# A change to a kernel

A Trainium2 kernel in raw Bass. Each change is traced through the code before it is run; then its result is given, and at the end why.

## The inputs

From the reference program:

~~~python
kernel_name = 'mk_metaformer_d2_conv_nchw256_r4_5c0ffc'
~~~

The reference program's inputs, by name, type and shape:

~~~text
x: float32 [4, 64, 56, 56]
L0_conv_conv1_w: float32 [16, 64]
L0_conv_bn_gamma: float32 [16]
L0_conv_bn_beta: float32 [16]
L0_conv_bn_mean: float32 [16]
L0_conv_bn_var: float32 [16]
L0_conv_conv2_w: float32 [196, 16]
L0_conv_conv2_b: float32 [196]
L0_ffn_gate_w: float32 [64, 16]
L0_ffn_gate_b: float32 [16]
L0_ffn_w1: float32 [16, 64, 128]
L0_ffn_w2: float32 [16, 64, 128]
L0_ffn_w3: float32 [16, 128, 64]
L1_conv_S1s: float32 [48, 64, 3, 3]
L1_conv_S2s: float32 [6, 72, 64]
L1_conv_U1s: float32 [6, 8, 64]
L1_conv_U2s: float32 [432, 64, 3, 3]
L1_conv_bias: float32 [64]
L1_ffn_U_i: float32 [64, 64]
L1_ffn_V_i: float32 [64, 64]
L1_ffn_b_i: float32 [64]
L1_ffn_U_f: float32 [64, 64]
L1_ffn_V_f: float32 [64, 64]
L1_ffn_b_f: float32 [64]
L1_ffn_U_c: float32 [64, 64]
L1_ffn_V_c: float32 [64, 64]
L1_ffn_b_c: float32 [64]
L1_ffn_U_o: float32 [64, 64]
L1_ffn_V_o: float32 [64, 64]
L1_ffn_b_o: float32 [64]
~~~

## The kernel

This version passes the check below. Parts that the changes do not touch are left out, as marked.

~~~python
# ... lines 1 to 5 stand in the diff
I32 = mybir.dt.int32
U32 = mybir.dt.uint32
ACT = mybir.ActivationFunctionType
ALU = mybir.AluOpType
AX = mybir.AxisListType
B, C, H, W = 4, 64, 56, 56
Q = B // 2
TOK = Q * W
K7, PAD7 = 7, 3
G, GC, CR = 4, 16, 16
E, HID = 16, 128
# ... lines 17 to 26 left out
LEAD = 4
LAG = 6
XN_ROWS = PAD7 + H + LEAD
N3_TOP = 5
N3_ROWS = N3_TOP + H + 3
X_ROWS = H + LEAD + 1
FIRST = LEAD + 4
# ... lines 34 to 63 stand in the diff
        def sb(name, shape, dt=F32):
            return ctx.enter_context(nc.sbuf_tensor(name, shape, dt))
# ... lines 66 to 69 left out
        X = sb("X", [128, X_ROWS, Q, W])
        XN = sb("XN", [128, XN_ROWS, Q, W + 2 * PAD7])
        N3 = sb("N3", [128, N3_ROWS, Q, W + 2])
        SL = sb("SL", [128, 4, Q, W])
        XC = sb("XC", [128, 4, Q, W])
        SQ = sb("SQ", [128, 4, Q, W])
        VE = sb("VE", [TOK, 4, 2])
        RS_Y = sb("RS_Y", [TOK, 4, 2])
        RSE = sb("RSE", [TOK, 4, 2, C])
        RSB = sb("RSB", [128, 4, Q, W])
        CST = sb("CST", [128, 4])
        XN2 = sb("XN2", [128, TOK])
        XN4 = sb("XN4", [128, TOK])
        XD2 = sb("XD2", [128, 2, TOK], F16)
        XD4 = sb("XD4", [128, 2, TOK], F16)
        X4S = sb("X4S", [128, 2 * TOK], F16)
        RES2A = sb("RES2A", [128, Q, W])
        RES2 = sb("RES2", [128, Q, W])
        RES3A = sb("RES3A", [128, Q, W])
        RES3 = sb("RES3", [128, Q, W])
        RES4A = sb("RES4A", [128, Q, W])
        RES4 = sb("RES4", [128, Q, W])
# ... lines 92 to 107 left out
        RED = sb("RED", [128, TOK], F16)
        ACC = sb("ACC", [128, 4 * TOK])
        PD = sb("PD", [128, 4 * TOK])
        PA = sb("PA", [128, 3 * TOK])
        STG = sb("STG", [128, 2, E, HID])
        WM = sb("WM", [128, 2, 2, E, HID], F16)
        W3 = sb("W3", [128, E, C])
        GW = sb("GW", [128, 2, E])
# ... lines 116 to 118 left out
        DP = sb("DP", [128, TOK], F16)
        DH = sb("DH", [2 * E, TOK], F16)
        XS = sb("XS", [128, 2 * TOK], F16)
        LG = sb("LG", [TOK, 2, E])
# ... lines 123 to 125 left out
        IXF = sb("IXF", [TOK, 2, 8])
        PT = sb("PT", [TOK, 2])
        PW = sb("PW", [TOK, 2, 2])
        DM = sb("DM", [TOK, 2, 2, E])
        IOTI = sb("IOTI", [TOK, E], I32)
        IOT = sb("IOT", [TOK, E])
        SI = sb("SI", [128, EG * 2 * TOK])
        VV = sb("VV", [128, EG * 2 * TOK])
        DBS = sb("DBS", [128, EG * 2 * TOK])
        HD = sb("HD", [128, 2, EG, 2, TOK])
# ... lines 136 to 160 left out
        ID = sb("ID", [128, 128])
        IDUP = sb("IDUP", [128, 2, 2, 128], F16)
        MEAN = sb("MEAN", [128, 128])
        MEAN2 = sb("MEAN2", [128, 2])
        GATES = [pb(f"GATES{k}") for k in range(2)]
        CT = pb("CT")
        TAPB = pb("TAPB")
        H1B = pb("H1B")
        H2B = pb("H2B")
        DB = pb("DB")
        YB = pb("YB")
# ... lines 172 to 175 left out
        REDF = TAPB[64:96, TOK:2 * TOK]
        YE, YC = YB[:, 0:TOK], YB[:, TOK:2 * TOK]
# ... lines 178 to 183 stand in the diff
         wm_hi, wm_lo, lead_mean, lead_xc, lead_sq, lead_var, lead_ve, lead_rs, lead_rsb, lead_rsc, lead_xn) = sems(
            "ld_x ld_rest ld_w ld_inv ld_exp set_pool set_act set_dve set_pe setup_step mean_set rep_set wc_set h_set "
            "wm_hi wm_lo lead_mean lead_xc lead_sq lead_var lead_ve lead_rs lead_rsb lead_rsc lead_xn")
# ... lines 187 to 194 stand in the diff
            "xs_done")
        (h1_done, si_done, h2_done, v_done, db_done, dbs_done, hd_done, hd7_done, w3_done) = expert_sems = sems(
            "h1_done si_done h2_done v_done db_done dbs_done hd_done hd7_done w3_done")
        (conv_done, slot3_done, slot2_done, res4a_done, res4_done) = row_sems = sems(
            "conv_done slot3_done slot2_done res4a_done res4_done")
        (dupx_done, x4_done, pre0_done, pre1_done, gates_done, step_in, o1_done, cell_done,
         t_done, rec_done, hd1_done, hd2_done, h_done, ocopy_done, oadd_done, ostored) = lstm_sems = sems(
            "dupx_done x4_done pre0_done pre1_done gates_done step_in o1_done cell_done "
            "t_done rec_done hd1_done hd2_done h_done ocopy_done oadd_done ostored")
# ... lines 204 to 210 stand in the diff
        ctx.enter_context(nc.allow_non_contiguous_dma(reason="small weights, transposed once"))
# ... lines 212 to 264 left out
        def window(row_j, i, j0, n):
            a = XN[:, row_j + i, :, j0:j0 + W]
            return bass.AP(a.tensor, a.offset, [a.ap[0], [1, n], a.ap[1], a.ap[2]])
# ... lines 268 to 274 stand in the diff
            pool.wait_ge(done, base + 1)
            for k in range(2):
                pool.tensor_tensor(RSE[:, 2 * k:2 * k + 2], RS_Y[:, 2 * k:2 * k + 2].unsqueeze(3).broadcast_to([TOK, 2, 2, C]),
                                   const(CONE, RSE[:, 2 * k:2 * k + 2]), ALU.mult).then_inc(done, 1)
        def out_half(pool, j, half):
            r = j - LAG
            ws = slice(half * HALF, (half + 1) * HALF)
            pool.wait_ge(h_done, 1 + r * W + (half + 1) * HALF)
            pool.wait_ge(ostored, 16 + 32 * r)
            for p in range(2):
                h = HIST[64 * p:64 * p + 64, ws, :].rearrange("z w (q p) -> z p q w", p=2)[:, p]
                pool.tensor_tensor(OUT[64 * p:64 * p + 64, :, ws], h,
                                   CST[64 * p:64 * p + 64, CHALF:CHALF + 1].unsqueeze(1).broadcast_to([64, Q, HALF]),
                                   ALU.mult).then_inc(ocopy_done, 1)
# ... lines 289 to 296 stand in the diff
            rsqrt_spread(pool, rs_step, 1 + RSN * j)
            pool.wait_ge(rsc_done, 1 + j + 1)
            pool.wait_ge(dup_done, 1 + j)
            pool.wait_ge(dupx_done, 1 + j)
# ... lines 301 to 304 left out
            pool.tensor_tensor(XN4[:, :].rearrange("z (q w) -> z q w", q=Q), XC[:, 3], RSB[:, 3], ALU.mult).then_inc(xn4_done, 1)
            x = 1 + XDN * j
            for k, (xd, xn) in enumerate(((XD2, XN2), (XD4, XN4))):
                s = 2 * k + 1
                pool.tensor_tensor(xd[:, 0].rearrange("z (q w) -> z q w", q=Q), XC[:, s], RSB[:, s], ALU.mult).then_inc(xd_step, 1)
# ... lines 310 to 325 stand in the diff
            pool.tensor_copy(RES2A[:, :, :], SL[:, 1]).then_inc(cp_step, 1)
            pool.tensor_copy(RES3A[:, :, :], SL[:, 2]).then_inc(cp_step, 1)
# ... lines 328 to 331 left out
            for xd, xn in ((XD2, XN2), (XD4, XN4)):
                pool.tensor_tensor(xd[:, 1], xn[:, :], xd[:, 0], ALU.subtract).then_inc(xd_step, 1)
            a = 1 + ACN * j
            for k in range(NG):
                if involution and k < NT:
# ... lines 337 to 389 stand in the diff
            pool.memset(W2T[:, :], 0.0).then_inc(set_pool, 1)
            pool.memset(BF[:, :, :], 0.0)
            pool.memset(GW[:, :, :], 0.0).then_inc(set_pool, 1)
# ... lines 393 to 424 left out
            pool.memset(N3[:, :, :, :], 0.0).then_inc(set_pool, 1)
            pool.wait_ge(lead_rsc, 2)
            pool.wait_ge(set_dve, 1)
# ... lines 428 to 498 stand in the diff
        def act_row(act, j, involution, lstm, experts, pre):
            for t in range(W):
# ... lines 501 to 513 left out
        def _(act):
# ... lines 515 to 536 left out
            with rows(act, LAG, H) as j:
                act_row(act, j, True, True, True, True)
# ... lines 539 to 585 stand in the diff
                        .then_inc(slot2_done, 1)
# ... lines 587 to 641 stand in the diff
            for t in range(W):
                if lstm:
# ... lines 644 to 773 left out
        def prefill(pe, c, k):
# ... lines 775 to 777 left out
            d, g = divmod(k - 3, 3)
# ... lines 779 to 792 stand in the diff
            for m in range(a, b):
                last = pe.matmul(TAPB[:, m * TOK:(m + 1) * TOK], WT[:, i * K7 + j0 + m].rearrange("z p g c -> z (p g c)"),
                                 RED[:, :], start=(m == 0), stop=True, skip_group_check=True)
            return last
# ... lines 797 to 807 left out
        def duplicate(pe, bank, xd):
            for p in range(2):
                for d in range(2):
                    last = pe.matmul(bank[:, p * TOK:(p + 1) * TOK], IDUP[:, d, p, :], xd[:, d, :],
# ... lines 812 to 868 stand in the diff
                    if k == 0:
                        pe.wait_ge(step_in, 1 + 2 * (j - LAG) * W)
# ... lines 871 to 898 stand in the diff
                        last = pe.matmul(DB[:, (2 * m + p) * TOK:(2 * m + p + 1) * TOK], SEL[:, p, EG * k + m, :], DP[:, :],
# ... lines 900 to 906 stand in the diff
                    if k == PRODUCTS - 1:
# ... lines 908 to 920 stand in the diff
                            pe.wait_ge(res4a_done, 1 + j + 1)
                        last = expert_out(pe, k, m, k == 0 and m == 0 and not pre)
# ... lines 923 to 952 stand in the diff
                    duplicate(pe, GATES[0], XD4).then_inc(dupx_done, 1)
# ... lines 954 to 966 left out
        def _(pe):
            pe.wait_ge(mean_set, 1)
            pe.wait_ge(ld_x, 16 * N_X)
# ... lines 970 to 979 stand in the diff
            pe.matmul(DB[0:96, 256:258], REP[0:CR, 0:96], BNS[:, :], start=True, stop=True, skip_group_check=True)
# ... lines 981 to 994 left out
            for k in range(9):
                bank, a = (H1B, C * k) if k < 8 else (H2B, 0)
# ... lines 997 to 1028 left out
~~~

## The check

Each version is built for the chip and then run in the instruction-level simulator with its race detector on. The run must end, and the outputs must be finite and agree with the reference within bounds. A version can fail by a data race, a semaphore race, a deadlock, NaN or inf, wrong values, a read of memory that it has not written, or a refusal by the build. The simulator fills memory that was never written with NaN and refuses most reads of bytes that still belong to an earlier tile.

## Change 1, to the kernel above

~~~diff
--- before.py
+++ after.py
@@ -1,5 +1,6 @@
 import concourse.bass as bass
 from concourse import mybir
+from collections import namedtuple
 from contextlib import ExitStack
 F32 = mybir.dt.float32
 F16 = mybir.dt.float16
@@ -34,30 +35,40 @@
 EG = 2
 NG = E // EG
 NT = K7
-MEAN_AT, XC_AT, SQ_AT, VAR_AT, VE_AT, RSB_AT, RSC_AT = (0, 1), (1, 2), 3, (4, 5), 6, (10, 11), 12
-CONV1_AT, RELU_AT, RED_AT = 2, (4, 5), 7
-EX0, EXP = 12, 5
-H1_AT = [EX0 + EXP * k for k in range(NG)]
-SI_AT = [s + 1 for s in H1_AT]
-H2_AT = [s + 1 for s in H1_AT]
-DB_AT = [s + 2 for s in H1_AT]
-VV_AT = [(s + 2, s + 3) for s in H1_AT]
-DBS_AT = [s + 4 for s in H1_AT[:-1]] + [H1_AT[-1] + 3]
-W3_AT = [(s + 8, s + 9) for s in H1_AT[:-1]] + [(H1_AT[-1] + 5, H1_AT[-1] + 6)]
-TAPA_AT = [s + 3 for s in H1_AT[:NT]]
-TAPD_AT = [(s + 4, s + 5) for s in H1_AT[:NT]]
-PROD_AT = [(s + 4, s + 5) for s in H1_AT[:NT]]
-CONV_AT = [2, 6, 7, 14, 19, 24, 29, 34, 39]
-LOGIT_AT, LG_AT, MAX_AT, IDX_AT, NM_AT, TANH_AT, PW_AT = 16, 18, 23, 28, 24, 27, 29
-GAT_AT, IXF_AT, DM_AT, DT_AT, DP_AT, DPLO_AT = 0, 3, ((4, 5), (6, 8)), (8, 9), 10, 11
-DUPX_AT, X4_AT = 44, 47
-DUP_AT, XS_AT = 54, 55
-OUT3_AT, OUT2_AT = 54, 53
+Places = namedtuple("Places", """MEAN MEAN_ORDER XC SQ VAR VE RSB RSC CONV1 RELU RED H1 SI H2 DB VV DBS HD W3 TAPA PA TAPD PROD CONV
+LOGIT LG MAX IDX NM TANH PW GAT IXF DM DT DP DPLO DUPX X4 DUP XS OUT3 OUT2 PRE0""")
+def main_places():
+    s = [12 + 5 * k for k in range(NG)]
+    return Places(
+        MEAN=(0, 1), MEAN_ORDER=(0, 1), XC=(1, 2), SQ=3, VAR=(4, 5), VE=6, RSB=(10, 11), RSC=12,
+        CONV1=2, RELU=(4, 5), RED=7,
+        H1=s, SI=[t + 1 for t in s], H2=[t + 1 for t in s], DB=[t + 2 for t in s], VV=[(t + 2, t + 3) for t in s],
+        DBS=[t + 4 for t in s[:-1]] + [s[-1] + 3], HD=[],
+        W3=[(t + 8, t + 9) for t in s[:-1]] + [(s[-1] + 5, s[-1] + 6)],
+        TAPA=[t + 3 for t in s[:NT]], PA=[], TAPD=[(t + 4, t + 5) for t in s[:NT]], PROD=[(t + 4, t + 5) for t in s[:NT]],
+        CONV=[2, 6, 7, 14, 19, 24, 29, 34, 39],
+        LOGIT=16, LG=18, MAX=23, IDX=28, NM=24, TANH=27, PW=29,
+        GAT=0, IXF=3, DM=((4, 5), (6, 8)), DT=(8, 9), DP=10, DPLO=11, DUPX=44, X4=47, DUP=54, XS=55, OUT3=54, OUT2=53,
+        PRE0={51: (0, 1, 2), 52: (3, 4), 53: (5, 6), 54: (7, 8)})
+def head_places():
+    s = [12 + 5 * k for k in range(NG)]
+    return Places(
+        MEAN=(2, 6), MEAN_ORDER=(1, 0), XC=(4, 7), SQ=8, VAR=(15, 15), VE=16, RSB=(27, 27), RSC=28,
+        CONV1=0, RELU=(1, 1), RED=2,
+        H1=[3] + [t + 2 for t in s[:-1]], SI=[4] + [t + 3 for t in s[:-1]], H2=[7] + [t + 3 for t in s[:-1]],
+        DB=s, VV=[(t + 1, t + 1) for t in s], DBS=[], HD=[t + 3 for t in s],
+        W3=[(t + 5, t + 6) for t in s[:-1]] + [(s[-1] + 5, s[-1] + 5)],
+        TAPA=[5] + [t + 4 for t in s[:NT - 1]], PA=[6] + s[1:NT], TAPD=[(t + 1, t + 1) for t in s[:NT]],
+        PROD=[(t + 2, t + 2) for t in s[:NT]],
+        CONV=[13, 15, 20, 25, 30, 35, 42, 45, 48],
+        LOGIT=41, LG=46, MAX=47, IDX=49, NM=48, TANH=50, PW=51,
+        GAT=0, IXF=0, DM=((0, 0), (0, 0)), DT=(1, 1), DP=2, DPLO=3, DUPX=50, X4=51, DUP=53, XS=54, OUT3=54, OUT2=54,
+        PRE0={55: tuple(range(9))})
 OUT_FREE_AT = (13, 48)
 PRODUCTS = 3 + 2 * 3
 PRE1_AT = {3: (0, 1, 2, 3, 4), 6: (5, 6, 7, 8)}
-PRE0_AT = {51: (0, 1, 2), 52: (3, 4), 53: (5, 6), 54: (7, 8)}
 SLOT = (2, 0, 1)
+MAIN, HEAD = main_places(), head_places()
 def build_program(nc, x, conv1_w, bn_gamma, bn_beta, bn_mean, bn_var, conv2_w, conv2_b, gate_w, gate_b,
                   w1, w2, w3, S1s, S2s, U1s, U2s, conv_bias, U_i, V_i, b_i, U_c, V_c, b_c, U_o, V_o, b_o, out):
     with ExitStack() as ctx:
@@ -178,6 +189,16 @@
         LOGITS = YB[0:TOK, 2 * TOK:2 * TOK + 2 * E]
         DT = TAPB[0:2 * E, 0:TOK]
         X4D = GATES[0][:, 0:2 * TOK]
+        def means(lstm):
+            return ((H1B, H2B) if lstm else GATES)
+        def variance(lstm):
+            return H2B[0:TOK, 0:8] if lstm else CT[0:TOK, 128:136]
+        def spread(lstm):
+            return DB if lstm else GATES[1]
+        def logits(lstm):
+            return LOGITS if lstm else CT[0:TOK, 144:144 + 2 * E]
+        def dispatch(lstm):
+            return DT if lstm else YB[0:2 * E, 256:256 + TOK]
         def sems(names):
             return [sem(n) for n in names.split()]
         (ld_x, ld_rest, ld_w, ld_inv, ld_exp, set_pool, set_act, set_dve, set_pe, setup_step, mean_set, rep_set, wc_set, h_set,
@@ -187,8 +208,8 @@
         (mean_done, xc_done, sq_done, var_done, ve_done, rs_step, rsb_done, rsc_done, xn_done, xn4_done, xd_step, cp_ready, cp_step) = \
             norm_sems = sems(
             "mean_done xc_done sq_done var_done ve_done rs_step rsb_done rsc_done xn_done xn4_done xd_step cp_ready cp_step")
-        (conv1_done, relu_done, redlo_done, tapa_done, cpa_done, tapd_done, prod_done, acc_step, slot1_done) = inv_sems = sems(
-            "conv1_done relu_done redlo_done tapa_done cpa_done tapd_done prod_done acc_step slot1_done")
+        (conv1_done, relu_done, redlo_done, tapa_done, cpa_done, pa_done, tapd_done, prod_done, acc_step, slot1_done) = inv_sems = sems(
+            "conv1_done relu_done redlo_done tapa_done cpa_done pa_done tapd_done prod_done acc_step slot1_done")
         (logit_done, gat_ready, gat_step, nm_done, tanh_done, pw_done, ixf_done, dm_done, dT_done, dp_step, dup_done,
          xs_done) = gate_sems = sems(
             "logit_done gat_ready gat_step nm_done tanh_done pw_done ixf_done dm_done dT_done dp_step dup_done "
@@ -204,7 +225,7 @@
         counted = norm_sems + inv_sems + gate_sems + expert_sems + row_sems + lstm_sems
         E_SKIP, C_SKIP = 2, 4
         left_out = {h1_done: E_SKIP * NG, si_done: E_SKIP * NG, h2_done: E_SKIP * NG, v_done: E_SKIP * NG * 2,
-                    db_done: E_SKIP * NG, dbs_done: E_SKIP * NG, hd_done: E_SKIP * NG, hd7_done: E_SKIP, w3_done: E_SKIP * NG,
+                    db_done: E_SKIP * NG, dbs_done: LAG * NG, cpa_done: LAG * NT, hd_done: E_SKIP * NG, hd7_done: E_SKIP, w3_done: E_SKIP * NG,
                     conv_done: C_SKIP, slot3_done: C_SKIP, dupx_done: C_SKIP, x4_done: C_SKIP,
                     pre0_done: C_SKIP}
         N_X = 2 * Q
@@ -268,7 +289,7 @@
         RSN = 3
         CPN = 4
         XDN = 4
-        ACN = 3 * NT + 1
+        ACN = 2 * NT + 1
         GAT = 3
         def rsqrt_spread(pool, done, base):
             pool.tensor_tensor(RS_Y[:, :, :], VE[:, :, :], const(CMHALF, VE[:, :, :]), ALU.pow).then_inc(done, 1)
@@ -289,8 +310,70 @@
             pool.wait_ge(ocopy_done, 1 + 4 * r + 2 * half + 2)
             pool.tensor_tensor(OUT[:, :, ws], OUT[:, :, ws], RES4[:, :, ws], ALU.add).then_inc(oadd_done, 1)
         def acc(k):
-            return 3 * k - 1 if k else 0
-        def pool_row(pool, j, involution, lstm, experts):
+            return 2 * k - 1 if k else 0
+        def accumulate(pool, j, k):
+            a = 1 + ACN * j + acc(k)
+            pool.wait_ge(pa_done, 1 + NT * j + k + 1)
+            if k == 0:
+                pool.wait_ge(prod_done, 1 + 2 * NT * j + 2)
+            else:
+                pool.wait_ge(acc_step, a)
+            pool.tensor_tensor(ACC[:, 0:3 * TOK], ACC[:, 0:3 * TOK], PA[:, :], ALU.add).then_inc(acc_step, 1)
+            if k:
+                pool.wait_ge(prod_done, 1 + 2 * NT * j + 2 * k + 2)
+                pool.wait_ge(acc_step, a + 1)
+                pool.tensor_tensor(ACC[:, :], ACC[:, :], PD[:, :], ALU.add).then_inc(acc_step, 1)
+        def slot1(pool, j):
+            n = 1 + ACN * j + 2 * NT - 1
+            pool.wait_ge(acc_step, n)
+            pool.tensor_tensor(ACC[:, 0:2 * TOK], ACC[:, 0:2 * TOK], ACC[:, 2 * TOK:4 * TOK], ALU.add).then_inc(acc_step, 1)
+            pool.wait_ge(acc_step, n + 1)
+            pool.tensor_tensor(ACC[:, 0:TOK], ACC[:, 0:TOK], ACC[:, TOK:2 * TOK], ALU.add).then_inc(acc_step, 1)
+            pool.wait_ge(acc_step, n + 2)
+            pool.wait_ge(cp_step, 1 + CPN * j + 4)
+            pool.tensor_tensor(SL[:, 1], ACC[:, 0:TOK].rearrange("z (q w) -> z q w", q=Q), X[:, j, :, :],
+                               ALU.add).then_inc(slot1_done, 1)
+        def pool_head_row(pool, j):
+            pool.wait_ge(slot1_done, 1 + j)
+            pool.wait_ge(slot2_done, 1 + j)
+            pool.wait_ge(slot3_done, 1 + j)
+            pool.wait_ge(cp_step, 1 + CPN * j)
+            pool.sem_inc(cp_ready, 1)
+            pool.tensor_copy(RES2[:, :, :], RES2A[:, :, :]).then_inc(cp_step, 1)
+            pool.tensor_copy(RES3[:, :, :], RES3A[:, :, :]).then_inc(cp_step, 1)
+            pool.wait_ge(cp_step, 1 + CPN * j + 2)
+            pool.sem_inc(cp_ready, 1)
+            pool.tensor_copy(RES4A[:, :, :], SL[:, 3]).then_inc(res4a_done, 1)
+            pool.tensor_copy(RES2A[:, :, :], SL[:, 1]).then_inc(cp_step, 1)
+            pool.tensor_copy(RES3A[:, :, :], SL[:, 2]).then_inc(cp_step, 1)
+            accumulate(pool, j, 0)
+            accumulate(pool, j, 1)
+            pool.wait_ge(ve_done, 1 + 2 * j + 2)
+            pool.wait_ge(rsb_done, 1 + j)
+            pool.wait_ge(rs_step, 1 + RSN * j)
+            rsqrt_spread(pool, rs_step, 1 + RSN * j)
+            accumulate(pool, j, 2)
+            pool.tensor_copy(SL[:, 0], X[:, j + (LEAD + 1), :, :])
+            accumulate(pool, j, 3)
+            pool.wait_ge(rsc_done, 1 + j + 1)
+            pool.wait_ge(dup_done, 1 + j)
+            pool.wait_ge(dupx_done, 1 + j)
+            pool.tensor_tensor(XN[:, j + (LEAD + PAD7), :, PAD7:PAD7 + W], XC[:, 0], RSB[:, 0], ALU.mult)
+            pool.tensor_tensor(XN2[:, :].rearrange("z (q w) -> z q w", q=Q), XC[:, 1], RSB[:, 1], ALU.mult)
+            pool.tensor_tensor(N3[:, j + (N3_TOP - 3), :, 1:1 + W], XC[:, 2], RSB[:, 2], ALU.mult).then_inc(xn_done, 1)
+            pool.tensor_tensor(XN4[:, :].rearrange("z (q w) -> z q w", q=Q), XC[:, 3], RSB[:, 3], ALU.mult).then_inc(xn4_done, 1)
+            accumulate(pool, j, 4)
+            for k, xd in enumerate((XD2, XD4)):
+                pool.tensor_tensor(xd[:, 0].rearrange("z (q w) -> z q w", q=Q), XC[:, 2 * k + 1], RSB[:, 2 * k + 1],
+                                   ALU.mult).then_inc(xd_step, 1)
+            accumulate(pool, j, 5)
+            pool.wait_ge(xn4_done, 1 + j + 1)
+            pool.wait_ge(xd_step, 1 + XDN * j + 2)
+            for xd, xn in ((XD2, XN2), (XD4, XN4)):
+                pool.tensor_tensor(xd[:, 1], xn[:, :], xd[:, 0], ALU.subtract).then_inc(xd_step, 1)
+            accumulate(pool, j, 6)
+            slot1(pool, j)
+        def pool_row(pool, j, involution):
             pool.wait_ge(ve_done, 1 + 2 * j + 2)
             pool.wait_ge(rsb_done, 1 + j)
             pool.wait_ge(rs_step, 1 + RSN * j)
@@ -310,16 +393,13 @@
             pool.wait_ge(slot2_done, 1 + j)
             pool.wait_ge(slot3_done, 1 + j)
             pool.wait_ge(cp_step, 1 + CPN * j)
-            if lstm:
-                pool.wait_ge(res4a_done, 1 + j)
-                pool.wait_ge(oadd_done, 1 + 2 * (j - LAG))
+            pool.wait_ge(res4a_done, 1 + j)
+            pool.wait_ge(oadd_done, 1 + 2 * (j - LAG))
             pool.sem_inc(cp_ready, 1)
-            if lstm:
-                pool.tensor_copy(RES4[:, :, :], RES4A[:, :, :]).then_inc(res4_done, 1)
+            pool.tensor_copy(RES4[:, :, :], RES4A[:, :, :]).then_inc(res4_done, 1)
             pool.tensor_copy(RES2[:, :, :], RES2A[:, :, :]).then_inc(cp_step, 1)
             pool.tensor_copy(RES3[:, :, :], RES3A[:, :, :]).then_inc(cp_step, 1)
-            if lstm:
-                pool.wait_ge(res4_done, 1 + j - LAG + 1)
+            pool.wait_ge(res4_done, 1 + j - LAG + 1)
             pool.wait_ge(cp_step, 1 + CPN * j + 2)
             pool.sem_inc(cp_ready, 1)
             pool.tensor_copy(RES4A[:, :, :], SL[:, 3]).then_inc(res4a_done, 1)
@@ -337,53 +417,35 @@
                     pool.wait_ge(cpa_done, 1 + NT * j + k + 1)
                     pool.tensor_tensor(PA[:, :].rearrange("z (k q w) -> z k q w", k=3, q=Q),
                                        PA[:, :].rearrange("z (k q w) -> z k q w", k=3, q=Q), window(j, k, 4, 3),
-                                       ALU.mult).then_inc(acc_step, 1)
-                if experts:
-                    pool.wait_ge(v_done, 1 + 2 * NG * j + 2 * k + (2 if k < NG - 1 else 1))
-                    pool.wait_ge(dbs_done, 1 + NG * j + k + 1)
-                    pool.wait_ge(w3_done, NG * j + k)
-                    if k < NG - 1:
-                        pool.tensor_tensor(HD[:, k % 2].rearrange("z e p n -> z (e p n)"), VV[:, :], DBS[:, :],
-                                           ALU.mult).then_inc(hd_done, 1)
-                    else:
-                        for m, done in enumerate((hd7_done, hd_done)):
-                            s = slice(2 * TOK * m, 2 * TOK * (m + 1))
-                            if m:
-                                pool.wait_ge(v_done, 1 + 2 * NG * j + 2 * k + 2)
-                            pool.tensor_tensor(HD[:, k % 2, m].rearrange("z p n -> z (p n)"), VV[:, s], DBS[:, s],
-                                               ALU.mult).then_inc(done, 1)
+                                       ALU.mult).then_inc(pa_done, 1)
+                pool.wait_ge(v_done, 1 + 2 * NG * j + 2 * k + (2 if k < NG - 1 else 1))
+                pool.wait_ge(dbs_done, 1 + NG * j + k + 1)
+                pool.wait_ge(w3_done, NG * j + k)
+                if k < NG - 1:
+                    pool.tensor_tensor(HD[:, k % 2].rearrange("z e p n -> z (e p n)"), VV[:, :], DBS[:, :],
+                                       ALU.mult).then_inc(hd_done, 1)
+                else:
+                    for m, done in enumerate((hd7_done, hd_done)):
+                        s = slice(2 * TOK * m, 2 * TOK * (m + 1))
+                        if m:
+                            pool.wait_ge(v_done, 1 + 2 * NG * j + 2 * k + 2)
+                        pool.tensor_tensor(HD[:, k % 2, m].rearrange("z p n -> z (p n)"), VV[:, s], DBS[:, s],
+                                           ALU.mult).then_inc(done, 1)
                 if involution and k < NT:
-                    n = acc(k)
-                    if k == 0:
-                        pool.wait_ge(prod_done, 1 + 2 * NT * j + 2)
-                    pool.wait_ge(acc_step, a + n + 1)
-                    pool.tensor_tensor(ACC[:, 0:3 * TOK], ACC[:, 0:3 * TOK], PA[:, :], ALU.add).then_inc(acc_step, 1)
-                    if k:
-                        pool.wait_ge(prod_done, 1 + 2 * NT * j + 2 * k + 2)
-                        pool.wait_ge(acc_step, a + n + 2)
-                        pool.tensor_tensor(ACC[:, :], ACC[:, :], PD[:, :], ALU.add).then_inc(acc_step, 1)
-                if lstm and k == 3:
+                    accumulate(pool, j, k)
+                if k == 3:
                     if involution:
                         pool.wait_ge(acc_step, a + acc(k + 1))
                     pool.wait_ge(hd_done, 1 + NG * j + k + 1)
                     out_half(pool, j, 0)
             if involution:
-                n = a + 3 * NT - 1
-                pool.wait_ge(acc_step, n)
-                pool.tensor_tensor(ACC[:, 0:2 * TOK], ACC[:, 0:2 * TOK], ACC[:, 2 * TOK:4 * TOK], ALU.add).then_inc(acc_step, 1)
-                pool.wait_ge(acc_step, n + 1)
-                pool.tensor_tensor(ACC[:, 0:TOK], ACC[:, 0:TOK], ACC[:, TOK:2 * TOK], ALU.add).then_inc(acc_step, 1)
-                pool.wait_ge(acc_step, n + 2)
-                pool.wait_ge(cp_step, 1 + CPN * j + 4)
-                pool.tensor_tensor(SL[:, 1], ACC[:, 0:TOK].rearrange("z (q w) -> z q w", q=Q), X[:, j, :, :],
-                                   ALU.add).then_inc(slot1_done, 1)
+                slot1(pool, j)
             else:
                 pool.wait_ge(cp_step, 1 + CPN * j + 4)
                 pool.tensor_tensor(SL[:, 1], CST[:, CZERO:CZERO + 1].unsqueeze(1).broadcast_to([128, Q, W]),
                                    CST[:, CZERO:CZERO + 1].unsqueeze(1).broadcast_to([128, Q, W]), ALU.mult).then_inc(slot1_done, 1)
-            if lstm:
-                pool.wait_ge(slot1_done, 1 + j + 1)
-                out_half(pool, j, 1)
+            pool.wait_ge(slot1_done, 1 + j + 1)
+            out_half(pool, j, 1)
         @block.gpsimd
         def _(pool):
             pool.memset(W1C[:, :, :, :], 0.0).then_inc(set_pool, 1)
@@ -428,71 +490,73 @@
             for i in range(LEAD):
                 pool.tensor_tensor(XN[:, i + PAD7, :, PAD7:PAD7 + W], XC[:, i], RSB[:, i], ALU.mult).then_inc(lead_xn, 1)
             with rows(pool, 0, 2) as j:
-                pool_row(pool, j, True, False, False)
+                pool_head_row(pool, j)
             pool.wait_ge(ld_rest, 16 * N_X)
             with rows(pool, 2, LAG) as j:
-                pool_row(pool, j, True, False, True)
+                pool_head_row(pool, j)
             with rows(pool, LAG, H) as j:
-                pool_row(pool, j, True, True, True)
+                pool_row(pool, j, True)
             with rows(pool, H, H + LAG) as j:
-                pool_row(pool, j, False, True, True)
+                pool_row(pool, j, False)
         def act_fill(act, j, t, involution, lstm, experts, pre):
-            if t == SQ_AT:
+            P = MAIN if lstm else HEAD
+            if t == P.SQ:
                 act.wait_ge(xc_done, 1 + 2 * j + 2)
                 act.activation(SQ[:, :, :, :], XC[:, :, :, :], ACT.Square).then_inc(sq_done, 1)
-            if t == VE_AT:
+            if t == P.VE:
                 act.wait_ge(var_done, 1 + j + 1)
                 act.wait_ge(rs_step, 1 + RSN * j)
-                vb = H2B[0:TOK, 0:8].rearrange("z (s p) -> z s p", s=4)
+                vb = variance(lstm).rearrange("z (s p) -> z s p", s=4)
                 for k, eps in ((0, LN_C_EPS), (1, LN_T_EPS)):
                     act.activation(VE[:, k:4:2], vb[:, k:4:2], ACT.Copy, bias=eps).then_inc(ve_done, 1)
-            if t == RSC_AT:
+            if t == P.RSC:
                 act.wait_ge(rsb_done, 1 + j + 1)
                 act.wait_ge(xn4_done, 1 + j)
-                act.activation(RSB[:, :, :, :].rearrange("z s q w -> z (s q w)"), DB[:, 0:4 * TOK], ACT.Copy).then_inc(rsc_done, 1)
+                act.activation(RSB[:, :, :, :].rearrange("z s q w -> z (s q w)"), spread(lstm)[:, 0:4 * TOK], ACT.Copy)\
+                    .then_inc(rsc_done, 1)
             if involution:
-                if t == RELU_AT[0]:
+                if t == P.RELU[0]:
                     act.wait_ge(conv1_done, 1 + j + 1)
                     act.wait_ge(redlo_done, 1 + j)
                     act.activation(RED[0:96, :], TAPB[0:96, 0:TOK], ACT.Relu, scale=BN[0:96, 0:1], bias=BN[0:96, 1:2])\
                         .then_inc(relu_done, 1)
-                if t == RELU_AT[1]:
+                if t == P.RELU[1]:
                     act.activation(REDF, TAPB[64:96, 0:TOK], ACT.Relu, scale=BN[64:96, 0:1], bias=BN[64:96, 1:2])\
                         .then_inc(relu_done, 1)
-                if t in TAPA_AT:
-                    k = TAPA_AT.index(t)
+                if lstm and t in P.TAPA:
+                    k = P.TAPA.index(t)
                     act.wait_ge(tapa_done, 1 + NT * j + k + 1)
-                    act.wait_ge(acc_step, 1 + ACN * j + (acc(k - 1) + 2 if k else 0))
+                    act.wait_ge(acc_step, 1 + ACN * j + (acc(k - 1) + 1 if k else 0))
                     act.activation(PA[:, :], TAPB[:, 0:3 * TOK], ACT.Copy).then_inc(cpa_done, 1)
-            if t == NM_AT:
+            if t == P.NM:
                 act.wait_ge(gat_step, 1 + GAT * j + 2)
                 act.activation(NMX[:, :], MX[:, :, 1], ACT.Copy, scale=-0.5).then_inc(nm_done, 1)
-            if t == TANH_AT:
+            if t == P.TANH:
                 act.wait_ge(nm_done, 1 + j + 1)
                 for p in range(2):
                     act.activation(PT[:, p:p + 1], MX[:, p, 0:1], ACT.Tanh, scale=0.5, bias=NMX[:, p:p + 1]).then_inc(tanh_done, 1)
-            if t == PW_AT:
+            if t == P.PW:
                 act.wait_ge(tanh_done, 1 + 2 * j + 2)
                 act.wait_ge(dm_done, 1 + 2 * j + 2)
                 for m, v in ((0, 0.5), (1, -0.5)):
                     act.activation(PW[:, :, m], PT[:, :], ACT.Copy, scale=v, bias=0.5).then_inc(pw_done, 1)
-            if t == DP_AT:
+            if t == P.DP:
                 act.wait_ge(dT_done, 1 + j + 1)
                 for dst in (DP, DH):
-                    act.activation(dst[0:2 * E, :], DT, ACT.Copy).then_inc(dp_step, 1)
-            if t == XS_AT:
+                    act.activation(dst[0:2 * E, :], dispatch(lstm), ACT.Copy).then_inc(dp_step, 1)
+            if t == P.XS:
                 act.wait_ge(dup_done, 1 + j + 1)
                 act.activation(XS[:, :], H1B[:, 0:2 * TOK], ACT.Copy).then_inc(xs_done, 1)
-            if pre and t == X4_AT:
+            if pre and t == P.X4:
                 act.wait_ge(dupx_done, 1 + j + 1)
                 act.activation(X4S[:, :], X4D[:, :], ACT.Copy).then_inc(x4_done, 1)
-            if experts and t in SI_AT:
-                k = SI_AT.index(t)
+            if experts and t in P.SI:
+                k = P.SI.index(t)
                 act.wait_ge(h1_done, 1 + NG * j + k + 1)
                 act.wait_ge(v_done, 1 + 2 * NG * j + 2 * k)
                 act.activation(SI[:, :], H1B[:, 0:EG * 2 * TOK], ACT.Silu, scale=1 / WSCALE).then_inc(si_done, 1)
-            if experts and t in DBS_AT:
-                k = DBS_AT.index(t)
+            if experts and lstm and t in P.DBS:
+                k = P.DBS.index(t)
                 act.wait_ge(db_done, 1 + NG * j + k + 1)
                 act.wait_ge(hd_done, 1 + NG * j + k)
                 act.activation(DBS[:, :], DB[:, 0:EG * 2 * TOK], ACT.Copy).then_inc(dbs_done, 1)
@@ -539,47 +603,67 @@
             with rows(act, H, H + LAG) as j:
                 act_row(act, j, False, True, True, True)
         def dve_fill(dve, j, t, involution, lstm, experts, pre):
-            for k in range(2):
-                if t == XC_AT[k]:
+            P = MAIN if lstm else HEAD
+            for n, k in enumerate(P.MEAN_ORDER):
+                if t == P.XC[n]:
                     s = slice(2 * k, 2 * k + 2)
-                    dve.wait_ge(mean_done, 1 + 2 * j + k + 1)
+                    dve.wait_ge(mean_done, 1 + 2 * j + n + 1)
                     dve.tensor_tensor(XC[:, s].rearrange("z s q w -> z (s q w)"), SL[:, s].rearrange("z s q w -> z (s q w)"),
-                                      (H1B, H2B)[k][:, 0:2 * TOK], ALU.subtract).then_inc(xc_done, 1)
-            if involution and t == RED_AT:
+                                      means(lstm)[k][:, 0:2 * TOK], ALU.subtract).then_inc(xc_done, 1)
+            if involution and t == P.RED:
                 dve.wait_ge(relu_done, 1 + 2 * j + 2)
                 dve.tensor_tensor(RED[64:96, :], REDF, RED[64:96, :], ALU.subtract).then_inc(redlo_done, 1)
+            if t in P.PA:
+                k = P.PA.index(t)
+                dve.wait_ge(tapa_done, 1 + NT * j + k + 1)
+                dve.wait_ge(acc_step, 1 + ACN * j + (acc(k - 1) + 1 if k else 0))
+                dve.tensor_tensor(PA[:, :].rearrange("z (k q w) -> z k q w", k=3, q=Q),
+                                  TAPB[:, 0:3 * TOK].rearrange("z (k q w) -> z k q w", k=3, q=Q), window(j, k, 4, 3),
+                                  ALU.mult).then_inc(pa_done, 1)
             if experts:
                 for h in range(2):
-                    if t in [v[h] for v in VV_AT]:
-                        k = [v[h] for v in VV_AT].index(t)
+                    if t in [v[h] for v in P.VV]:
+                        k = [v[h] for v in P.VV].index(t)
                         s = slice(2 * TOK * h, 2 * TOK * (h + 1))
                         if h == 0:
                             dve.wait_ge(db_done, 1 + NG * j + k + 1)
                         dve.tensor_tensor(VV[:, s], SI[:, s], H2B[:, s], ALU.mult).then_inc(v_done, 1)
             if involution:
                 for h in range(2):
-                    if t in [v[h] for v in PROD_AT]:
-                        k = [v[h] for v in PROD_AT].index(t)
+                    if t in [v[h] for v in P.PROD]:
+                        k = [v[h] for v in P.PROD].index(t)
                         s = slice(2 * TOK * h, 2 * TOK * (h + 1))
                         dve.wait_ge(tapd_done, 1 + 2 * NT * j + 2 * k + h + 1)
                         dve.tensor_tensor((PD if k else ACC)[:, s].rearrange("z (k q w) -> z k q w", k=2, q=Q),
                                           TAPB[:, s].rearrange("z (k q w) -> z k q w", k=2, q=Q), window(j, k, 2 * h, 2),
                                           ALU.mult).then_inc(prod_done, 1)
-            gating(dve, j, t)
-            if t == DPLO_AT:
+            if experts and t in P.HD:
+                k = P.HD.index(t)
+                dve.wait_ge(v_done, 1 + 2 * NG * j + 2 * k + 2)
+                dve.wait_ge(w3_done, NG * j + k)
+                if k < NG - 1:
+                    dve.tensor_tensor(HD[:, k % 2].rearrange("z e p n -> z (e p n)"), VV[:, :], DB[:, 0:EG * 2 * TOK],
+                                      ALU.mult).then_inc(hd_done, 1)
+                else:
+                    for m, done in enumerate((hd7_done, hd_done)):
+                        s = slice(2 * TOK * m, 2 * TOK * (m + 1))
+                        dve.tensor_tensor(HD[:, k % 2, m].rearrange("z p n -> z (p n)"), VV[:, s], DB[:, s],
+                                          ALU.mult).then_inc(done, 1)
+            gating(dve, j, t, P, lstm)
+            if t == P.DPLO:
                 dve.wait_ge(dp_step, 1 + 3 * j + 2)
-                dve.tensor_tensor(DP[32:64, :], DT, DH[:, :], ALU.subtract).then_inc(dp_step, 1)
+                dve.tensor_tensor(DP[32:64, :], dispatch(lstm), DH[:, :], ALU.subtract).then_inc(dp_step, 1)
             if lstm and t == OUT_FREE_AT[0]:
                 dve.wait_ge(ocopy_done, 1 + 4 * (j - LAG))
                 dve.sem_inc(gat_ready, 1)
             if lstm and t == OUT_FREE_AT[1]:
                 dve.wait_ge(ocopy_done, 1 + 4 * (j - LAG) + 2)
                 dve.sem_inc(gat_ready, 1)
-            if pre and t == OUT3_AT:
+            if pre and t == P.OUT3:
                 dve.wait_ge(w3_done, 1 + NG * (j + 1))
                 dve.scalar_tensor_tensor(out=SL[:, 3], in0=YC.rearrange("z (q w) -> z q w", q=Q), scalar=CB[:, 0:1],
                                          in1=RES3[:, :, :], op0=ALU.add, op1=ALU.add).then_inc(slot3_done, 1)
-            if t == OUT2_AT:
+            if t == P.OUT2:
                 if experts:
                     dve.wait_ge(w3_done, 1 + NG * (j + 1))
                     dve.tensor_tensor(SL[:, 2], RES2[:, :, :], YE.rearrange("z (q w) -> z q w", q=Q), ALU.add)\
@@ -587,55 +671,58 @@
                 else:
                     dve.wait_ge(cp_step, 1 + CPN * j + 4)
                     dve.tensor_copy(SL[:, 2], RES2[:, :, :]).then_inc(slot2_done, 1)
-        def gating(dve, j, t):
+        def gating(dve, j, t, P, lstm):
             a = 1 + GAT * j
-            if t == GAT_AT:
+            if t == P.GAT:
                 dve.wait_ge(pw_done, 1 + 2 * j)
                 dve.wait_ge(dT_done, 1 + j)
                 dve.wait_ge(gat_step, a)
                 dve.sem_inc(gat_ready, 1)
-            if t == IXF_AT:
+            if t == P.IXF:
                 dve.tensor_copy(IXF[:, :, 0:2], IX[:, :, 0:2]).then_inc(ixf_done, 1)
             for p in range(2):
                 for m in range(2):
-                    if t == DM_AT[p][m]:
+                    if t == P.DM[p][m]:
                         if p == 0 and m == 0:
                             dve.wait_ge(ixf_done, 1 + j + 1)
                         last = dve.tensor_scalar(DM[:, m, p, :], IOT[:, :], IXF[:, p, m:m + 1], PW[:, p, m:m + 1],
                                                  ALU.is_equal, ALU.mult)
                         if p == 1:
                             last.then_inc(dm_done, 1)
-            if t == LG_AT:
+            if t == P.LG:
                 dve.wait_ge(logit_done, 1 + j + 1)
                 dve.tensor_tensor(LG[:, :, :].rearrange("z p e -> z (p e)"), GBB[:, :, :].rearrange("z p e -> z (p e)"),
-                                  LOGITS, ALU.add).then_inc(gat_step, 1)
-            if t == MAX_AT:
+                                  logits(lstm), ALU.add).then_inc(gat_step, 1)
+            if t == P.MAX:
                 dve.wait_ge(gat_step, a + 1)
                 dve.wait_ge(tanh_done, 1 + 2 * j)
                 dve.sem_inc(gat_ready, 1)
                 for p in range(2):
                     last = dve.max(MX[:, p, :], LG[:, p, :])
                 last.then_inc(gat_step, 1)
-            if t == IDX_AT:
+            if t == P.IDX:
                 dve.wait_ge(gat_step, a + 2)
                 dve.sem_inc(gat_ready, 1)
                 for p in range(2):
                     last = dve.max_index(IX[:, p, :], MX[:, p, :], LG[:, p, :])
                 last.then_inc(gat_step, 1)
         def fill_registers(dve, j, t, involution, lstm, experts):
-            if lstm and t < W - 1:
+            P = MAIN if lstm else HEAD
+            if not lstm:
+                return
+            if t < W - 1:
                 n = (j - LAG) * W + t + 1
                 dve.to_reg(1 + n + 1)
                 dve.to_reg(1 + 2 * n + 2)
-            if t == DM_AT[0][0]:
+            if t == P.DM[0][0]:
                 dve.to_reg(1 + j + 1)
-            if t == RED_AT:
+            if t == P.RED:
                 dve.to_reg(1 + 2 * j + 2)
             for k in range(NG):
-                if experts and t == VV_AT[k][0]:
+                if experts and t == P.VV[k][0]:
                     dve.to_reg(1 + NG * j + k + 1)
-                if involution and k < NT and t in PROD_AT[k]:
-                    h = PROD_AT[k].index(t)
+                if involution and k < NT and t in P.PROD[k]:
+                    h = P.PROD[k].index(t)
                     dve.to_reg(1 + 2 * NT * j + 2 * k + h + 1)
                     dve.to_reg(window(j, k, 2 * h, 2).offset)
         def dve_row(dve, j, involution, lstm, experts, pre):
@@ -779,14 +866,14 @@
             xs = X4S[:, :].rearrange("z (p q w) -> z p q w", p=2, q=Q)[:, :, :, c * HALF:(c + 1) * HALF]
             return pe.matmul(GATES[c][:, SLOT[g] * TOK:(SLOT[g] + 1) * TOK].rearrange("z (q p t) -> z p q t", q=Q, p=2),
                              UX[:, d, g].rearrange("z m c -> z (m c)"), xs, start=False, stop=False, skip_group_check=True)
-        def variances(pe, a, b):
+        def variances(pe, bank, a, b):
             for k in range(a, b):
-                last = pe.matmul(H2B[0:TOK, 2 * k:2 * k + 2], SQ[:, k].rearrange("z q w -> z (q w)"), MEAN2[:, :],
+                last = pe.matmul(bank[:, 2 * k:2 * k + 2], SQ[:, k].rearrange("z q w -> z (q w)"), MEAN2[:, :],
                                  start=True, stop=True, skip_group_check=True)
             return last
-        def spread_rs(pe, a, b):
+        def spread_rs(pe, bank, a, b):
             for k in range(a, b):
-                last = pe.matmul(DB[:, k * TOK:(k + 1) * TOK], RSE[:, k].rearrange("z p c -> z (p c)"),
+                last = pe.matmul(bank[:, k * TOK:(k + 1) * TOK], RSE[:, k].rearrange("z p c -> z (p c)"),
                                  ID[0:TOK, 0:TOK], start=True, stop=True, skip_group_check=True)
             return last
         def taps(pe, i, j0, a, b):
@@ -812,57 +899,65 @@
                                      start=(p == 0 and d == 0), stop=(d == 1), skip_group_check=True)
             return last
         def pe_fill(pe, j, t, involution, lstm, experts, pre):
-            for k in range(2):
-                if t == MEAN_AT[k]:
-                    if k == 0:
-                        pe.wait_ge(slot1_done, 1 + j)
+            P = MAIN if lstm else HEAD
+            for n, k in enumerate(P.MEAN_ORDER):
+                if t == P.MEAN[n]:
+                    if n == 0:
                         pe.wait_ge(xs_done, 1 + j)
                         pe.wait_ge(xn4_done, 1 + j)
                         pe.wait_ge(sq_done, 1 + j)
+                    if k == 0:
+                        pe.wait_ge(slot1_done, 1 + j)
+                        if not lstm:
+                            pe.wait_ge(x4_done, 1 + j)
                     else:
                         pe.wait_ge(slot2_done, 1 + j)
                         pe.wait_ge(slot3_done, 1 + j)
-                    pe.matmul((H1B, H2B)[k][:, 0:2 * TOK], MEAN[:, :], SL[:, 2 * k:2 * k + 2].rearrange("z s q w -> z (s q w)"),
+                    pe.matmul(means(lstm)[k][:, 0:2 * TOK], MEAN[:, :], SL[:, 2 * k:2 * k + 2].rearrange("z s q w -> z (s q w)"),
                               start=True, stop=True, skip_group_check=True).then_inc(mean_done, 1)
             if involution:
-                if t == CONV1_AT:
+                if t == P.CONV1:
                     pe.wait_ge(prod_done, 1 + 2 * NT * j)
                     pe.matmul(TAPB[0:96, 0:TOK], W1C[:, :, :, :].rearrange("z r p o -> z (r p o)"),
                               XN[:, j + PAD7, :, PAD7:PAD7 + W], start=True, stop=True).then_inc(conv1_done, 1)
-                if t in TAPA_AT:
-                    k = TAPA_AT.index(t)
+                if t in P.TAPA:
+                    k = P.TAPA.index(t)
                     if k == 0:
                         pe.wait_ge(redlo_done, 1 + j + 1)
-                        pe.wait_ge(dp_step, 1 + 3 * j + 3)
+                        if lstm:
+                            pe.wait_ge(dp_step, 1 + 3 * j + 3)
                     else:
                         pe.wait_ge(prod_done, 1 + 2 * NT * j + 2 * k)
                     taps(pe, k, 4, 0, 3).then_inc(tapa_done, 1)
-                if t in [v[0] for v in TAPD_AT]:
-                    k = [v[0] for v in TAPD_AT].index(t)
-                    pe.wait_ge(cpa_done, 1 + NT * j + k + 1)
+                if t in [v[0] for v in P.TAPD]:
+                    k = [v[0] for v in P.TAPD].index(t)
+                    pe.wait_ge(cpa_done if lstm else pa_done, 1 + NT * j + k + 1)
                     if k > 1:
-                        pe.wait_ge(acc_step, 1 + ACN * j + acc(k - 1) + 3)
+                        pe.wait_ge(acc_step, 1 + ACN * j + acc(k - 1) + 2)
                     taps(pe, k, 0, 0, 3).then_inc(tapd_done, 1)
+                    if not lstm:
+                        taps(pe, k, 0, 3, 4).then_inc(tapd_done, 1)
             for k in range(2):
-                if t == VAR_AT[k]:
+                if t == P.VAR[k]:
                     if k == 0:
                         pe.wait_ge(sq_done, 1 + j + 1)
-                    last = variances(pe, 2 * k, 2 * k + 2)
+                    last = variances(pe, variance(lstm), 2 * k, 2 * k + 2)
                     if k == 1:
                         last.then_inc(var_done, 1)
             for k in range(2):
-                if t == RSB_AT[k]:
+                if t == P.RSB[k]:
                     if k == 0:
                         pe.wait_ge(rs_step, 1 + RSN * j + 3)
-                        pe.wait_ge(dbs_done, 1 + NG * j)
-                    last = spread_rs(pe, 2 * k, 2 * k + 2)
+                        if lstm:
+                            pe.wait_ge(dbs_done, 1 + NG * j)
+                    last = spread_rs(pe, spread(lstm), 2 * k, 2 * k + 2)
                     if k == 1:
                         last.then_inc(rsb_done, 1)
-            if t == LOGIT_AT:
+            if t == P.LOGIT:
                 pe.wait_ge(xn_done, 1 + j + 1)
                 if not pre:
                     pe.wait_ge(slot2_done, 1 + j)
-                pe.matmul(LOGITS, XN2[:, :], GW[:, :, :].rearrange("z p e -> z (p e)"), start=not pre, stop=True,
+                pe.matmul(logits(lstm), XN2[:, :], GW[:, :, :].rearrange("z p e -> z (p e)"), start=not lstm or not pre, stop=True,
                           skip_group_check=True).then_inc(logit_done, 1)
             if lstm:
                 for k in PRE1_AT.get(t, ()):
@@ -871,28 +966,29 @@
                     last = prefill(pe, 1, k)
                     if k == PRODUCTS - 1:
                         last.then_inc(pre1_done, 1)
-            if experts and t in H1_AT:
-                k = H1_AT.index(t)
+            if experts and t in P.H1:
+                k = P.H1.index(t)
                 pe.wait_ge(si_done, 1 + NG * j + k)
-                if k == 0:
+                if k == 0 and lstm:
                     pe.wait_ge(xc_done, 1 + 2 * j + 2)
                 expert_in(pe, H1B, 0, k).then_inc(h1_done, 1)
-            if involution and t in [v[1] for v in TAPD_AT]:
-                k = [v[1] for v in TAPD_AT].index(t)
+            if involution and lstm and t in [v[1] for v in P.TAPD]:
+                k = [v[1] for v in P.TAPD].index(t)
                 pe.wait_ge(prod_done, 1 + 2 * NT * j + 2 * k + 1)
                 taps(pe, k, 0, 3, 4).then_inc(tapd_done, 1)
-            if experts and t in H2_AT:
-                k = H2_AT.index(t)
-                if k == 0:
+            if experts and t in P.H2:
+                k = P.H2.index(t)
+                if k == 0 and lstm:
                     pe.wait_ge(ve_done, 1 + 2 * j + 2)
                 pe.wait_ge(v_done, 1 + 2 * NG * j + 2 * k)
                 expert_in(pe, H2B, 1, k).then_inc(h2_done, 1)
-            if experts and t in DB_AT:
-                k = DB_AT.index(t)
+            if experts and t in P.DB:
+                k = P.DB.index(t)
                 pe.wait_ge(hd_done, 1 + NG * j + k)
                 pe.wait_ge(si_done, 1 + NG * j + k + 1)
                 if k == 0:
-                    pe.wait_ge(rsc_done, 1 + j + 1)
+                    if lstm:
+                        pe.wait_ge(rsc_done, 1 + j + 1)
                     pe.wait_ge(dp_step, 1 + 3 * j + 3)
                 for m in range(EG):
                     for p in range(2):
@@ -900,7 +996,7 @@
                                          start=(m == 0 and p == 0), stop=True, skip_group_check=True)
                 last.then_inc(db_done, 1)
             if pre:
-                for k in PRE0_AT.get(t, ()):
+                for k in P.PRE0.get(t, ()):
                     if k == 0:
                         pe.wait_ge(x4_done, 1 + j + 1)
                     last = prefill(pe, 0, k)
@@ -908,13 +1004,13 @@
                         last.then_inc(pre0_done, 1)
             if experts:
                 for m in range(EG):
-                    if t in [v[m] for v in W3_AT]:
-                        k = [v[m] for v in W3_AT].index(t)
+                    if t in [v[m] for v in P.W3]:
+                        k = [v[m] for v in P.W3].index(t)
                         if m == 0 and k < NG - 1:
                             pe.wait_ge(hd_done, 1 + NG * j + k + 1)
                         if k == NG - 1:
                             pe.wait_ge((hd7_done, hd_done)[m], (1 + j + 1, 1 + NG * (j + 1))[m])
-                        if m == 0 and k == 0:
+                        if m == 0 and k == 0 and lstm:
                             pe.wait_ge(gat_step, 1 + GAT * j + 1)
                         if m == 1 and k == NG - 1:
                             pe.wait_ge(cp_step, 1 + CPN * j + 4)
@@ -923,30 +1019,30 @@
                         if m == EG - 1:
                             last.then_inc(w3_done, 1)
             for k in range(9):
-                if pre and t == CONV_AT[k]:
+                if pre and t == P.CONV[k]:
                     di, dj = divmod(k, 3)
-                    if k and CONV_AT[k - 1] <= LG_AT < CONV_AT[k]:
+                    if lstm and k and P.CONV[k - 1] <= P.LG < P.CONV[k]:
                         pe.wait_ge(gat_step, 1 + GAT * j + 1)
                     last = pe.matmul(YC, WC[:, k, :], N3[:, j + (N3_TOP - 5 + di), :, dj:dj + W],
                                      start=(k == 0), stop=(k == 8), skip_group_check=True)
                     if k == 8:
                         last.then_inc(conv_done, 1)
             for m in range(2):
-                if t == DT_AT[m]:
+                if t == P.DT[m]:
                     pe.wait_ge(dm_done, 1 + 2 * j + m + 1)
-                    if involution and m == 0:
+                    if involution and lstm and m == 0:
                         pe.wait_ge(redlo_done, 1 + j + 1)
-                    last = pe.matmul(DT, DM[:, m].rearrange("z p e -> z (p e)"), ID[0:TOK, 0:TOK], start=(m == 0),
+                    last = pe.matmul(dispatch(lstm), DM[:, m].rearrange("z p e -> z (p e)"), ID[0:TOK, 0:TOK], start=(m == 0),
                                      stop=(m == 1), skip_group_check=True)
                     if m == 1:
                         last.then_inc(dT_done, 1)
-            if t == DUP_AT:
+            if t == P.DUP:
                 if experts:
                     pe.wait_ge(si_done, 1 + NG * (j + 1))
                 pe.wait_ge(xd_step, 1 + 4 * j + 4)
                 duplicate(pe, H1B, XD2).then_inc(dup_done, 1)
             if pre:
-                if t == DUPX_AT:
+                if t == P.DUPX:
                     pe.wait_ge(xd_step, 1 + 4 * j + 4)
                     if lstm:
                         pe.wait_ge(step_in, 1 + 2 * ((j - LAG) * W + HALF))
@@ -970,10 +1066,10 @@
             pe.matmul(H1B[:, 0:4 * TOK], MEAN[:, :], X[:, 0:LEAD].rearrange("z s q w -> z (s q w)"), start=True, stop=True)\
                 .then_inc(lead_mean, 1)
             pe.wait_ge(lead_sq, 1)
-            variances(pe, 0, LEAD).then_inc(lead_var, 1)
+            variances(pe, variance(True), 0, LEAD).then_inc(lead_var, 1)
             pe.wait_ge(set_pool, 6)
             pe.wait_ge(lead_rs, RSN)
-            spread_rs(pe, 0, LEAD).then_inc(lead_rsb, 1)
+            spread_rs(pe, spread(True), 0, LEAD).then_inc(lead_rsb, 1)
             pe.wait_ge(rep_set, 1)
             pe.wait_ge(lead_rsc, 2)
             pe.matmul(DB[:, 0:G * K7 * K7], REP[:, :], W2T[:, :], start=True, stop=True, skip_group_check=True)
~~~

### Trace

**1. Hunk inventory.**
- Constants become `Places`: MAIN keeps the old timings, and HEAD is a new schedule for rows 0 to 5.
- New helpers: `means` (GATES in head), `variance` (CT 128:136), `spread` (GATES[1]), `logits` (CT 144:176), `dispatch` (YB 256:368).
- A new semaphore `pa_done`; `ACN` goes from 3*NT+1 to 2*NT+1; `left_out` changes for `dbs_done` and `cpa_done`.
- Pool: `accumulate`, `slot1`, `pool_head_row`; `pool_row` loses its `lstm`/`experts` branches.
- ACT: the PA copy and the DBS copy are main-only; new banks for VE, RSC and DP.
- DVE: PA and HD products read PSUM directly in head; the order of the means is swapped.
- PE: new banks, waits made conditional on `lstm`, and the fourth tap merged into TAPD in head.
- Preamble: the variance and spread calls take a bank.

**2. Do the new accumulator counts agree?** `accumulate` adds one `acc_step` for k=0 and two for k=1..6, which is 13. `slot1` adds two, giving 15 = 2*7+1. `acc(k)` = 2k-1, so k=1 starts at 1 and k=6 at 11, and `n = 1 + ACN*j + 13` is where `slot1` begins. ACT's `acc(k-1) + 1` names the PA add of k-1 (k=1 gives 1). PE's `acc(k-1) + 2` names the PD add of k-1 (k=2 gives 3). In main, `a + acc(4)` = a+7 is the state after k=3. All consistent.

**3. Are the skipped increments replaced?** `dbs_done` receives nothing in six head rows and `left_out` holds LAG*NG = 48. Main's row 6 waits `1 + NG*6` = 49. `cpa_done` likewise: 42, and row 6 waits 42+k+2. `pa_done` gets 7 per row from DVE in head and from Pool in main, rows 0 to 55.

**4. Mean banks.** PE at t=2 writes GATES[1]. Its last reader is ACT's RSC in row j-1, and `pe.wait_ge(xn4_done, 1 + j)` follows RSC through Pool's `rsc_done` wait. At t=6 GATES[0] is written after `x4_done >= 1+j`; in rows 0 to 4 that is met by the initial 1+4, and in row 5 it needs row 4's X4. DUPX at t=50 overwrites GATES[0] after `xd_step`, hence after XC was computed. Row 4's prefill is overwritten in row 5 and then produced again by row 5's PRE0 at t=55.

**5. Dispatch in YB.** Columns 256 to 368 lie clear of YE, YC and LOGITS. At t=1 PE writes YB. Could DVE still read YB in OUT2 or OUT3 of row j-1? PE waits `dm_done`, incremented by a row-j DVE instruction queued behind them; the Trainium skill states that VectorE's queue is strict FIFO. DPLO reads YB at t=3, and the next PE write there in expert rows (conv t=13, W3 t=17) follows DB at t=12, which waits `dp_step, 1 + 3 * j + 3`. In rows 0 and 1 the next writer is the next row's dispatch, again behind `dm_done`.

**6. Deadlock search.** Pool needs `ve_done` (ACT t=16, var t=15, sq t=8) between accumulate 1 and 2. PE's TAPD k=3 (t=28) needs accumulate 2, and RSB at t=27 needs only the rsqrt before it. TAPD k=5 (t=38) needs accumulate 4, which sits behind `rsc_done` (ACT t=28, after RSB t=27). DUP at t=53 needs XD after accumulate 5, which needs the k=5 products from t=39. No cycle appears in the printed lines.

**7. SBUF reuse in head.** SL[:,0] is overwritten after `ve_done`, which follows both XC subtractions. DVE's `PROD` k=0 writes ACC; could `slot1` of row j-1 still read it? PE's mean at t=6 waits `slot1_done, 1 + j`, before TAPD k=0 at t=13. Convolution taps di=2 read N3 row j+2 at t=42, 45 and 48, after LOGIT's `xn_done` wait at t=41. DVE's HD products wait `v_done` and `w3_done`, and the next VV write waits `db_done`, behind PE's `hd_done` wait at DB. These close.

**8. TAPB at the start of a head row.** Conv1 at t=0 waits for the previous row's `prod_done`. RELU and RED follow in turn, and TAPA k=0 waits `redlo_done`. TAPA k≥1 waits `prod_done, 1 + 2*NT*j + 2*k`, so both products of k-1 have left the bank. TAPD waits `pa_done`, so DVE's PA read has finished.

**9. The fourth tap.** In head, PE issues:
`taps(pe, k, 0, 0, 3).then_inc(tapd_done, 1)` and directly after it `taps(pe, k, 0, 3, 4).then_inc(tapd_done, 1)`.
The first writes TAPB columns 0:336, the second 336:448. DVE's products are shared code: `dve.wait_ge(tapd_done, 1 + 2 * NT * j + 2 * k + h + 1)`, reading `TAPB[:, s]`.

Row 0, k=1: the value before TAPD is 1+2 = 3. After tap m=2 it is 4. The h=0 product waits for 1+2+0+1 = 4, so it may read columns 0:224 while m=3 is still writing 336:448. Does anything else hold either side? In main the fourth tap has its own slot with `pe.wait_ge(prod_done, 1 + 2 * NT * j + 2 * k + 1)`, and the change makes that block `involution and lstm`. In head PE has no wait between the two tap calls, and DVE's h=0 wait asks only for the first increment.

**10. Does that count as a conflict?** The bytes differ, but TAPB is one 2 KiB bank: 448 fp32 columns are 1792 bytes, over the same partitions. The Trainium skill's PSUM page says a TensorE write and a VectorE read on one bank and quadrant collide even at disjoint columns, and that the hardware neither arbitrates nor stalls. The printed code guards this case elsewhere: conv into YC waits `gat_step` around LG's read of other columns of YB.

**11. Is DVE late enough by chance?** For row 0, k=0, DVE may still be in XC when m=3 ends. For k=1, experts is off: after PA k=1 (t=17) DVE's next printed fill work is PROD at t=19, so it is already waiting on `tapd_done` when m=2 completes. PE runs m=3 straight on. Nothing orders the two, and timing favours overlap. It recurs for later k and in all six head rows.

**12. Remaining places.** HD reads only DB from PSUM, and DB's next write waits `hd_done`. Logits in CT use `start=True`; LG reads them at t=46, and W3's last wait on `hd_done` (DVE t=50) puts row 6's PE behind it. The preamble calls keep the old banks. The remaining lines of `act_row`, `dve_row` and PE's row body are left out.

**13. Weighing.** Counts, skipped increments and the new banks hold in the printed lines. The one fault is the head's fourth tap, which writes bank TAPB unordered with DVE's first product. It is met in row 0, before any output. Forecast: the race detector reports a PSUM bank conflict between PE and DVE on TAPB.

Verdict before the run: it fails with a data race (chance of passing: 13 in 100).

### Result

The version failed with a data race.

~~~text
PsumBankConflict: PSUM bank conflict (core 0): DVE READ(TAPB) and the earlier PE WRITE(TAPB) both use PSUM bank 3, partitions 0-31, and nothing orders them: the earlier instruction is PE instruction #24 and engine DVE is only synchronized with PE instructions through #23.
Prior Instruction I-6894 :  PE Matmult out=[dt.float32@TAPB_set+336:[[512, 128], [1, 112]]] in=[dt.float16@RED_set:[[112, 128], [1, 112]], dt.float16@WT_set+384:[[6272, 128], [1, 128]]] start_tensor_calc=False stop_tensor_calc=True tile_size=(128, 128) tile_position=(0, 0)  update:S[tapd_done]++1
Current Instruction I-3402 : DVE TensorTensor out=[dt.float32@ACC_set:[[448, 128], [1, 224]]] in=[dt.float32@TAPB_set:[[512, 128], [1, 224]], dt.float32@XN_set:R[DVE_tmp_3405][[7812, 128], [1, 2], [62, 2], [1, 56]]] op=AluOpType.mult  update:S[prod_done]++1
~~~

## Trying a fix

Step 9 found this. I-6894 is the fourth tap, PE instruction #24, at TAPB column 336; I-3402 is DVE's first product, synchronized through #23, the third tap. In head rows that product must count both `tapd_done` increments; waiting there keeps PE's merged slot.

~~~diff
--- before.py
+++ after.py
@@ -634,5 +634,5 @@
                         k = [v[h] for v in P.PROD].index(t)
                         s = slice(2 * TOK * h, 2 * TOK * (h + 1))
-                        dve.wait_ge(tapd_done, 1 + 2 * NT * j + 2 * k + h + 1)
+                        dve.wait_ge(tapd_done, 1 + 2 * NT * j + 2 * k + (h if lstm else 1) + 1)
                         dve.tensor_tensor((PD if k else ACC)[:, s].rearrange("z (k q w) -> z k q w", k=2, q=Q),
                                           TAPB[:, s].rearrange("z (k q w) -> z k q w", k=2, q=Q), window(j, k, 2 * h, 2),
~~~

Both head products now wait for 2*k+2 increments in the row, so the fourth tap is complete before either read of TAPB. PE needs no DVE product between its two tap calls, so no cycle arises. Main rows keep the value that `fill_registers` prepares, and no total changes. The new risk is small; a second fault in the moved banks or in left-out row bodies, hidden by this early stop, weighs more. Chance of passing: 80 in 100.

The patched version passed the check.

The run confirms that waiting for both increments orders the fourth tap before DVE's first product, and no second fault showed; the patched version was not run on a chip. It cures the fault with no surplus order. It gives up only the first product's start before the fourth tap, the conflicting overlap itself; the merged slot stays. PE could instead wait on `prod_done` between its tap calls, as main rows do.

## Why change 1 failed

The deciding rule, from the message and the Trainium skill's PSUM page, is that two engines' accesses to one bank and quadrant with nothing to order them conflict even at disjoint columns. Before the change DVE had the same product wait, but PE held the fourth tap behind `pe.wait_ge(prod_done, 1 + 2 * NT * j + 2 * k + 1)`. The change keeps that block only for `lstm`.

On a chip, by the skill page, harm comes when the two overlap: PSUM_COLLISION and wrong data.

The trace in hindsight. Step 9 decided it and step 10 supplied the bank rule. The count of 4 for row 0, k=1 recomputes, as does 448 columns as 1792 bytes. Step 11 looked to k=1 because DVE might be late at k=0; the run flagged the pair already at k=0, since the checker judges ordering rather than timing. Its timing remark was a guess. The patched version passed, so in the simulator the closed doubts on counts, deadlock and new banks hold there. The parts of step 12 left open rested on left-out lines.

To carry over. When a schedule change moves or merges PE writes to one PSUM bank, or drops a wait between them, check that every other engine's access to the same bank and quadrant is ordered with each of those writes, even at disjoint columns: for instance, the access waits for an increment that covers the write, or the write waits for one that covers the access.
